# A change to a kernel

A Trainium2 kernel in raw Bass. Each change is traced through the code before it is run; then its result is given, and at the end why.

## The inputs

The reference program's inputs, by name, type and shape:

~~~text
L0_attn_x: float32 [2, 1024, 128]
L0_attn_w_qkv: float32 [384, 128]
L0_attn_w_out: float32 [128, 128]
L0_attn_b_out: float32 [128]
L0_ffn_Wg: float32 [128, 8]
L0_ffn_w1: float32 [128, 512]
L0_ffn_w2: float32 [512, 128]
L1_attn_in_proj_w: float32 [512, 128]
L1_attn_in_proj_b: float32 [512]
L1_attn_conv_w: float32 [256, 1, 4]
L1_attn_conv_b: float32 [256]
L1_attn_x_proj_w: float32 [40, 256]
L1_attn_dt_proj_w: float32 [256, 8]
L1_attn_dt_proj_b: float32 [256]
L1_attn_A_log: float32 [256, 16]
L1_attn_D_param: float32 [256]
L1_attn_out_proj_w: float32 [128, 256]
L1_attn_out_proj_b: float32 [128]
L1_ffn_w_up: float32 [512, 128]
L1_ffn_w_down: float32 [128, 512]
~~~

## The kernel

This version passes the check below. Parts that the changes do not touch are left out, as marked.

~~~python
from contextlib import ExitStack
import concourse.bass as bass
from concourse import mybir
F32 = mybir.dt.float32
BF16 = mybir.dt.bfloat16
ALU = mybir.AluOpType
ACT = mybir.ActivationFunctionType
AX = mybir.AxisListType
P = 128
CH = 512
TPC = CH // P
LN_EPS = 1e-5
RMS_EPS = 1e-8
F32_EPS = 1.1920928955078125e-07
MASKED = -1.0e30
FREE = 2
def macaron_kernel(nc, x_in, w_qkvT, w_outT, b_out, Wg, w1, w2, in_wT, in_b, conv_w, conv_b,
                   xp_wT, dt_wT, dt_b, A_log, D_param, op_wT, op_b, upT, downT, out):
    B, L, D = x_in.shape
    T = B * L
    NT = T // P
    NC = T // CH
    TPB = L // P
    E = Wg.shape[1]
    DFF = w1.shape[1]
    KB = DFF // P
    H, HD, WIN = 16, 8, 64
    JG = 4
    HPG = H // JG
    DI = in_wT.shape[1] // 2
    HV = DI // P
    DC = conv_w.shape[1]
    NS = A_log.shape[1]
    RK = dt_wT.shape[0]
# ... lines 35 to 37 left out
    with ExitStack() as ctx:
        def sb(name, shape, dt=F32):
            return ctx.enter_context(nc.sbuf_tensor(name, shape, dt))
        def sem(name):
            return ctx.enter_context(nc.semaphore(name))
# ... lines 43 to 64 left out
        identb = sb("identb", [P, P], BF16)
        ones = sb("ones", [P, P])
        mask = sb("mask", [P, NT, P], BF16)
        qmask = sb("qmask", [P, HPG])
# ... lines 69 to 97 left out
        qm = sb("qm", [P, HPG, P])
        kT = sb("kT", [P, P // 2 + P])
        ssub = sb("ssub", [P, JG, HPG * P])
        pT = sb("pT", [P, 2, HPG * P])
        smax = sb("smax", [P, H])
# ... lines 103 to 118 left out
        va = du[:, :, :].rearrange("p q (s h e) -> p q s h e", s=2, h=H)
# ... lines 120 to 124 left out
        bank = [ctx.enter_context(nc.psum_tensor(f"bank{i}", [P, 512], F32)) for i in range(4)]
        bk45 = ctx.enter_context(nc.psum_tensor("bk45", [P, 1024], F32))
        bk67 = ctx.enter_context(nc.psum_tensor("bk67", [P, 1024], F32))
        psT, psD = bk45[:, 0:512], bk45[:, 512:1024]
        psG, psQ = bk67[:, 0:512], bk67[:, 512:1024]
# ... lines 130 to 133 left out
        set_attn = sem("set_attn")
# ... lines 135 to 141 left out
        def layer_norm_semaphores(name, ternary=False):
            return {
                "stats": sem(name + "_stats"),
                "ln_step": sem(name + "_lnstep"),
                "nscale": sem(name + "_nscale") if ternary else None,
                "veps": sem(name + "_veps"),
                "rstd": sem(name + "_rstd"),
                "xn": sem(name + "_xn"),
                "xpose": sem(name + "_xpose"),
            }
        class Ffn:
            def __init__(self, name, ternary, w_up, w_down, func):
# ... lines 154 to 167 left out
                else:
                    self.logit = sem(name + "_logit")
                    self.topd = sem(name + "_topd")
                    self.tope = sem(name + "_tope")
                    self.scale = sem(name + "_scale")
        moe0 = Ffn("moe0", False, w1s, w2s, ACT.Relu)
        moe1 = Ffn("moe1", False, w1s, w2s, ACT.Relu)
        ter0 = Ffn("ter0", True, wup, wdn, ACT.Gelu)
        ter1 = Ffn("ter1", True, wup, wdn, ACT.Gelu)
        at = {k: sem("at_" + k) for k in (
            "xw", "xsh", "qkv", "qk", "v", "s", "max", "nmax", "exp",
            "rden", "p", "pt", "pts", "pvg", "pv", "cx", "op", "xupd", "ksh")} | layer_norm_semaphores("at")
        m1 = {k: sem("m1_" + k) for k in (
            "xT", "proj", "xb", "cstep", "conv", "u", "g")} | layer_norm_semaphores("m1")
# ... lines 182 to 188 left out
        def xs(tok0, n):
            return x[:, bass.ds(tok0, n)]
        carried = [0]
        def carry_wait_vector():
            carried[0] += 1
            nc.vector.tensor_copy(carrier[:, carried[0]:carried[0] + 1], half[:, 0:1])
        def stepper(eng, s, base):
            count = [0]
            def link(ins):
                count[0] += 1
                ins.then_inc(s, 1)
                eng.wait_ge(s, base + count[0])
            return link
        LN_DVE = {False: 1, True: 4}
        def ln_stats(dve, r, idx, tok0, nt, ternary):
            link = stepper(dve, r["ln_step"], idx * LN_DVE[ternary])
            for i in range(nt):
                last = nc.vector.bn_stats(stats[:, i, :], xs(tok0 + i * D, D))
            link(last)
            carry_wait_vector()
            for i in range(nt):
                last = nc.vector.bn_aggr(mv[:, i, :], stats[:, i, :])
            last.then_inc(r["stats"], 1)
        def ln_apply(dve, r, idx, tok0, nt, ternary):
            dve.wait_ge(r["rstd"], idx + 1)
            scale = powers[:, 0:nt]
            if ternary:
                link = stepper(dve, r["ln_step"], idx * LN_DVE[ternary] + 1)
                link(nc.vector.tensor_tensor(rr[:, 0:nt], powers[:, TPC:TPC + nt], powers[:, 0:nt], ALU.mult))
                carry_wait_vector()
                nc.vector.tensor_scalar(rr[:, 0:nt], rr[:, 0:nt], RMS_EPS, None, ALU.add).then_inc(r["ln_step"], 1)
                dve.wait_ge(r["ln_step"], idx * LN_DVE[ternary] + 3)
                nc.vector.reciprocal(sd[:, 0:nt], rr[:, 0:nt]).then_inc(r["ln_step"], 1)
                dve.wait_ge(r["ln_step"], idx * LN_DVE[ternary] + 4)
                scale = nscale[:, 0:nt]
                nc.vector.tensor_tensor(scale, powers[:, 0:nt], sd[:, 0:nt], ALU.mult).then_inc(r["nscale"], 1)
                dve.wait_ge(r["nscale"], idx + 1)
            if not isinstance(idx, int) or idx > 0:
                dve.wait_ge(r["xpose"], idx)
            for i in range(nt):
                last = nc.vector.tensor_scalar(xn[:, i * D:(i + 1) * D], xs(tok0 + i * D, D), mv[:, i, 0:1],
                                               scale[:, i:i + 1], ALU.subtract, ALU.mult)
            last.then_inc(r["xn"], 1)
        def ln_pool(pool, r, idx, nt, ternary):
            pool.wait_ge(r["stats"], idx + 1)
            last = nc.gpsimd.tensor_tensor(veps[:, 0:nt], mv[:, 0:nt, 1], lneps[:, 0:nt], ALU.add)
            n = nt
            if ternary:
                last = nc.gpsimd.tensor_tensor(veps[:, TPC:2 * TPC], mv[:, :, 1], zeros[:, 0:TPC], ALU.add)
                n = 2 * TPC
            last.then_inc(r["veps"], 1)
            pool.wait_ge(r["veps"], idx + 1)
            nc.gpsimd.tensor_tensor(powers[:, 0:n], veps[:, 0:n], lnpow[:, 0:n], ALU.pow).then_inc(r["rstd"], 1)
        def ffn_vector(dve, f, before, count):
            dve.wait_ge(before, count)
            def gate(c):
# ... lines 245 to 255 left out
                link(nc.vector.tensor_tensor(g12[:, :, :], tope[:, :, 0:2],
                                             gz[:, 1, :].rearrange("p (i o) -> p i o", o=1).to_broadcast([P, TPC, 2]),
                                             ALU.mult))
                link(nc.vector.tensor_tensor(gz[:, 2, :], g12[:, :, 0], g12[:, :, 1], ALU.add))
                link(nc.vector.tensor_scalar(gz[:, 3, :], gz[:, 2, :], F32_EPS, 2.0, ALU.max, ALU.mult))
                link(nc.vector.reciprocal(gz[:, 4, :], gz[:, 3, :]))
                link(nc.vector.tensor_tensor(gn[:, :, :], g12[:, :, :],
                                             gz[:, 4, :].rearrange("p (i o) -> p i o", o=1).to_broadcast([P, TPC, 2]),
                                             ALU.mult))
                nc.vector.tensor_tensor(gs[:, :], gn[:, :, 0], gn[:, :, 1], ALU.add).then_inc(f.scale, 1)
            def rms(c):
                link = stepper(dve, f.gstep, c * 2)
                dve.wait_ge(f.ssq, c + 1 + FREE)
                nc.vector.tensor_scalar(gz[:, 0, :], psG[:, 0:TPC], 1.0 / DFF, None, ALU.mult).then_inc(f.gsum, 1)
                dve.wait_ge(f.rms, c + 1)
                link(nc.vector.tensor_scalar(gz[:, 2, :], gz[:, 1, :], RMS_EPS, 2.0, ALU.add, ALU.mult))
                link(nc.vector.reciprocal(gs[:, :], gz[:, 2, :]))
            def update(c):
                dve.wait_ge(f.down, c + 1)
                if not f.ternary:
                    dve.wait_ge(f.scale, c + 1)
                for i in range(TPC):
                    at_ = c * CH + i * D
                    last = nc.vector.scalar_tensor_tensor(out=xs(at_, D), in0=psD[:, i * D:(i + 1) * D],
                                                          scalar=gs[:, i:i + 1], in1=xs(at_, D),
                                                          op0=ALU.mult, op1=ALU.add)
                last.then_inc(f.xupd, 1)
            side = rms if f.ternary else gate
            t_ = f.ternary
            ln_stats(dve, f.ln, 0, 0, TPC, t_)
# ... lines 286 to 296 left out
        def ffn_pool(pool, f):
            def squares(c):
                for k in range(KB):
                    pool.wait_ge(f.h, c * KB + k + 1)
                    if not isinstance(c, int) or c > 0:
                        pool.wait_ge(f.ssq, c + FREE)
                    nc.gpsimd.tensor_tensor(hsq[:, k, :], hT[:, k, :], hT[:, k, :], ALU.mult).then_inc(f.hsq, 1)
            def root(c):
                pool.wait_ge(f.gsum, c + 1)
                nc.gpsimd.tensor_tensor(gz[:, 1, :], gz[:, 0, :], half[:, 0:TPC], ALU.pow).then_inc(f.rms, 1)
# ... lines 307 to 318 left out
        def transposes(pe, xn_s, xpose_s, xT_s, idx):
            pe.wait_ge(xn_s, idx + 1)
            if not isinstance(idx, int) or idx > 0:
                pe.wait_ge(xT_s, idx)
            for i in range(TPC):
                last = nc.tensor.transpose(psT[:, i * P:(i + 1) * P], xn[:, i * P:(i + 1) * P], ident[:, :])
            last.then_inc(xpose_s, 1)
        def ffn_tensor(pe, f):
            def up(c):
                pe.wait_ge(f.xT, c + 1)
                if not f.ternary:
                    if not isinstance(c, int) or c > 0:
                        pe.wait_ge(f.topd, c + FREE)
                    for i in range(TPC):
                        last = nc.tensor.matmul(psG[:, i * 8:(i + 1) * 8], xT[:, i * P:(i + 1) * P], wg[:, :],
                                                start=True, stop=True)
                    last.then_inc(f.logit, 1)
                for k in range(KB):
                    nc.tensor.matmul(bank[k][:, :], f.w_up[:, k * P:(k + 1) * P], xT[:, :],
                                     start=True, stop=True).then_inc(f.up, 1)
            def down(c):
                if not isinstance(c, int) or c > 0:
                    pe.wait_ge(f.xupd, c + FREE)
                for k in range(KB):
                    pe.wait_ge(f.h, c * KB + k + 1)
                    for i in range(TPC):
                        last = nc.tensor.matmul(psD[:, i * P:(i + 1) * P], hT[:, k, i * P:(i + 1) * P],
                                                f.w_down[:, k, :], start=(k == 0 and i == 0), stop=(k == KB - 1),
                                                skip_group_check=True)
                last.then_inc(f.down, 1)
                if f.ternary:
                    for k in range(KB):
                        pe.wait_ge(f.hsq, c * KB + k + 1)
                        for i in range(TPC):
                            last = nc.tensor.matmul(psG[:, i:i + 1], hsq[:, k, i * P:(i + 1) * P], ones[:, 0:1],
                                                    start=(k == 0 and i == 0), stop=(k == KB - 1),
                                                    skip_group_check=True)
                    last.then_inc(f.ssq, 1)
            transposes(pe, f.xn, f.xpose, f.xT, 0)
            with pe.Fori(0, NC - 1) as c:
                up(c)
                transposes(pe, f.xn, f.xpose, f.xT, c + 1)
                down(c)
            up(NC - 1)
            down(NC - 1)
        def copy_xT(act, xpose_s, xT_s, used_s, used, idx):
            act.wait_ge(xpose_s, idx + 1)
            if not isinstance(idx, int) or idx > 0:
                act.wait_ge(used_s, used)
            nc.scalar.copy(xT[:, :], psT).then_inc(xT_s, 1)
        def ffn_scalar(act, f):
            def hidden(c):
                for k in range(KB):
                    act.wait_ge(f.up, c * KB + k + 1)
                    nc.scalar.activation(hT[:, k, :], bank[k][:, :], f.func).then_inc(f.h, 1)
            def gate(c):
                act.wait_ge(f.topd, c + 1 + FREE)
                nc.scalar.activation(tope[:, :, :], topd[:, :, :], ACT.Exp).then_inc(f.tope, 1)
            if f.ternary:
                nc.scalar.preload_act_table(f.func)
            copy_xT(act, f.xpose, f.xT, f.up, 0, 0)
            with act.Fori(0, NC - 1) as c:
                hidden(c)
                copy_xT(act, f.xpose, f.xT, f.up, (c + 1) * KB, c + 1)
                if not f.ternary:
                    gate(c)
            hidden(NC - 1)
            if not f.ternary:
                gate(NC - 1)
        def is_tile(t):
            return not isinstance(t, int) or 0 <= t < NT
        def after(t):
            return not isinstance(t, int) or t >= 0
        def over_tiles(eng, body):
            body(0, 0)
            body(1, 1)
            with eng.Fori(0, NT // 2 - 2) as pair:
                for q in range(2):
                    body(pair * 2 + 2 + q, q)
            for t in range(NT - 2, NT + 2):
                body(t, t % 2)
        scores_bank = [bank[0], bank[1], bank[2], bank[0]]
        def attn_vector(dve):
            dve.wait_ge(moe0.xupd, NC + FREE)
            psP = bank[3][:, P:2 * P]
            def context(t):
                dve.wait_ge(at["pv"], t + 1)
                nc.vector.tensor_copy(cxT[:, :], psD).then_inc(at["cx"], 1)
            def maxima(t, j):
                heads = slice(j * HPG, (j + 1) * HPG)
                dve.wait_ge(at["s"], t * JG + j + 1)
                nc.vector.tensor_reduce(smax[:, heads], scores_bank[j][:, :].rearrange("p (a k) -> p a k", a=HPG),
                                        AX.X, ALU.max).then_inc(at["max"], 1)
                dve.wait_ge(at["max"], t * JG + j + 1)
                nc.vector.tensor_scalar(nmax[:, heads], smax[:, heads], -1.0, None, ALU.mult).then_inc(at["nmax"], 1)
            def sums(t, j):
                heads = slice(j * HPG, (j + 1) * HPG)
                dve.wait_ge(at["exp"], t * JG + j + 1)
                nc.vector.reciprocal(rden[:, heads], den[:, heads]).then_inc(at["rden"], 1)
            def update(t):
                dve.wait_ge(at["op"], t + 1)
                nc.vector.tensor_tensor(xs(t * D, D), psP, xs(t * D, D), ALU.add).then_inc(at["xupd"], 1)
            def body(t, q):
                if after(t - 2):
                    context(t - 2)
                if is_tile(t + 1):
                    ln_stats(dve, at, t + 1, t * D + D, 1, False)
                if is_tile(t):
                    maxima(t, 0)
                if is_tile(t + 1):
                    ln_apply(dve, at, t + 1, t * D + D, 1, False)
                if is_tile(t):
                    maxima(t, 1)
                    sums(t, 0)
                if after(t - 2):
                    update(t - 2)
                if is_tile(t):
                    maxima(t, 2)
                    sums(t, 1)
                    maxima(t, 3)
                    sums(t, 2)
                    sums(t, 3)
            ln_stats(dve, at, 0, 0, 1, False)
            ln_apply(dve, at, 0, 0, 1, False)
            over_tiles(dve, body)
        def attn_pool(pool):
            ln_pool(pool, at, 0, 1, False)
            def tile(t):
                if is_tile(t + 1):
                    ln_pool(pool, at, t + 1, 1, False)
                for j in range(JG):
                    probs = ssub[:, j, :].rearrange("p (a k) -> p a k", a=HPG)
                    r = rden[:, j * HPG:(j + 1) * HPG].rearrange("p (a o) -> p a o", o=1).to_broadcast([P, HPG, P])
                    pool.wait_ge(at["rden"], t * JG + j + 1)
                    nc.gpsimd.tensor_tensor(probs, probs, r, ALU.mult).then_inc(at["p"], 1)
            with pool.Fori(0, NT - 1) as t:
                tile(t)
            tile(NT - 1)
        def attn_tensor(pe):
            psX = bank[3][:, 0:P]
            psP = bank[3][:, P:2 * P]
            psPT = [psT, psG]
            def xpose(t):
                pe.wait_ge(at["xn"], t + 1)
                if after(t - 3):
                    pe.wait_ge(at["xupd"], t - 2)
                nc.tensor.transpose(psX, xn[:, 0:P], ident[:, :]).then_inc(at["xpose"], 1)
            def qkv(t):
                pe.wait_ge(at["xw"], t + 1)
                if not isinstance(t, int) or t > 0:
                    pe.wait_ge(at["qk"], t)
                    pe.wait_ge(at["v"], t)
                for n in range(2):
                    nc.tensor.matmul(psQ[:, n * P:(n + 1) * P], wqkv[:, n * P:(n + 1) * P], xw[:, 64:64 + P],
                                     start=True, stop=True)
                for s in range(2):
                    last = nc.tensor.matmul(psQ[:, (2 + s) * P:(3 + s) * P], xw[:, 64 * s:64 * s + P],
                                            wqkv[:, 2 * P:3 * P], start=True, stop=True)
                last.then_inc(at["qkv"], 1)
            def scores(t, j0):
                if j0 == 0:
                    pe.wait_ge(at["qk"], t + 1)
                for j in (j0, j0 + 1):
                    if j == JG - 1:
                        pe.wait_ge(at["exp"], t * JG + 1)
                    elif after(t - 1):
                        pe.wait_ge(at["exp"], t * JG - (0, 2, 1)[j])
                    nc.tensor.matmul(scores_bank[j][:, :].rearrange("p (a k) -> p a k", a=HPG), identb[:, :],
                                     mask[:, bass.ds(t, 1), :].to_broadcast([P, HPG, P]),
                                     start=True, stop=False, skip_group_check=True)
                for a in range(HPG):
                    for j in (j0, j0 + 1):
                        for s in range(2):
                            last = nc.tensor.matmul(scores_bank[j][64 * s:64 * s + 64, a * P:(a + 1) * P],
                                                    qm[32 * j:32 * j + 32, a, 64 * s:64 * s + 64],
                                                    kT[32 * j:32 * j + 32, 64 * s:64 * s + P],
                                                    start=False, stop=True, skip_group_check=True)
                        if a == HPG - 1:
                            last.then_inc(at["s"], 1)
            def prob_t(t, j):
                pe.wait_ge(at["p"], t * JG + j + 1)
                if j >= 2:
                    pe.wait_ge(at["pts"], t * JG + j - 1)
                elif not isinstance(t, int) or t > 0:
                    pe.wait_ge(at["pts"], t * JG + j - 1)
                for a in range(HPG):
                    last = nc.tensor.transpose(psPT[j % 2][:, a * P:(a + 1) * P], ssub[:, j, a * P:(a + 1) * P],
                                               ident[:, :])
                last.then_inc(at["pt"], 1)
            def values(t, q, j):
                pe.wait_ge(at["pts"], t * JG + j + 1)
                if j == 0:
                    pe.wait_ge(at["v"], t + 1)
                    if after(t - 1):
                        pe.wait_ge(at["cx"], t)
                for s in range(2):
                    for a in range(HPG):
                        last = nc.tensor.matmul(psD[32 * a:32 * a + 32, j * P + 64 * s:j * P + 64 * s + 64],
                                                va[:, q, s, j * HPG + a, :],
                                                pT[:, j % 2, a * P + 64 * s:a * P + 64 * s + 64],
                                                start=True, stop=True, skip_group_check=True)
                if j == JG - 1:
                    last.then_inc(at["pv"], 1)
                else:
                    last.then_inc(at["pvg"], 1)
            def body(t, q):
                if is_tile(t - 1):
                    prob_t(t - 1, 0)
                    prob_t(t - 1, 1)
                if is_tile(t):
                    scores(t, 0)
                if after(t - 2):
                    project(t - 2)
                if is_tile(t - 1):
                    values(t - 1, 1 - q, 0)
                    prob_t(t - 1, 2)
                    values(t - 1, 1 - q, 1)
                    prob_t(t - 1, 3)
                if is_tile(t + 1):
                    xpose(t + 1)
                if is_tile(t):
                    scores(t, 2)
                if is_tile(t + 1):
                    qkv(t + 1)
                if is_tile(t - 1):
                    values(t - 1, 1 - q, 2)
                    values(t - 1, 1 - q, 3)
            def project(t):
                pe.wait_ge(at["cx"], t + 1)
                for j in range(JG):
                    nc.tensor.matmul(psP, cxT[:, j * P:(j + 1) * P], wo[:, j, :], start=(j == 0), stop=False)
                nc.tensor.matmul(psP, ones[0:1, :], bo[0:1, :], start=False, stop=True).then_inc(at["op"], 1)
            xpose(0)
            qkv(0)
            over_tiles(pe, body)
        def attn_scalar(act):
            psX = bank[3][:, 0:P]
            psPT = [psT, psG]
            def copy_x(t):
                if not isinstance(t, int) or t > 0:
                    act.wait_ge(at["qkv"], t)
                    nc.scalar.copy(xw[:, 0:64], xw[:, P:P + 64]).then_inc(at["xsh"], 1)
                    act.wait_ge(at["xsh"], t)
                act.wait_ge(at["xpose"], t + 1)
                nc.scalar.copy(xw[:, 64:64 + P], psX).then_inc(at["xw"], 1)
            def copy_qk(t):
                act.wait_ge(at["qkv"], t + 1)
                if not isinstance(t, int) or t > 0:
                    act.wait_ge(at["s"], t * JG)
                    nc.scalar.copy(kT[:, 0:64], kT[:, P:P + 64]).then_inc(at["ksh"], 1)
                for a in range(HPG):
                    nc.scalar.activation(qm[:, a, :], psQ[:, 0:P], ACT.Copy, scale=qmask[:, a:a + 1])
                if not isinstance(t, int) or t > 0:
                    act.wait_ge(at["ksh"], t)
                nc.scalar.copy(kT[:, 64:64 + P], psQ[:, P:2 * P]).then_inc(at["qk"], 1)
            def copy_v(t, q):
                act.wait_ge(at["qkv"], t + 1)
                if after(t - 2):
                    act.wait_ge(at["pv"], t - 1)
                nc.scalar.copy(va[:, q, :, :, 0:HD], psQ[:, 2 * P:4 * P].rearrange("p (s h e) -> p s h e", s=2, e=HD)
                               ).then_inc(at["v"], 1)
            def probs(t, j):
                act.wait_ge(at["nmax"], t * JG + j + 1)
                if after(t - 1):
                    act.wait_ge(at["pt"], t * JG - JG + j + 1)
                for a in range(HPG):
                    h = j * HPG + a
                    last = nc.scalar.activation(ssub[:, j, a * P:(a + 1) * P], scores_bank[j][:, a * P:(a + 1) * P],
                                                ACT.Exp, bias=nmax[:, h:h + 1], accum_out=den[:, h:h + 1])
                last.then_inc(at["exp"], 1)
            def probs_t(t, j):
                act.wait_ge(at["pt"], t * JG + j + 1)
                if j >= 2:
                    act.wait_ge(at["pvg"], t * (JG - 1) + j - 1)
                elif not isinstance(t, int) or t > 0:
                    act.wait_ge(at["pv"], t)
                nc.scalar.copy(pT[:, j % 2, :], psPT[j % 2]).then_inc(at["pts"], 1)
            def body(t, q):
                before, here, behind = is_tile(t - 1), is_tile(t), is_tile(t + 1)
                if before:
                    probs_t(t - 1, 0)
                    probs_t(t - 1, 1)
                if here:
                    probs(t, 0)
                if before:
                    probs_t(t - 1, 2)
                if here:
                    probs(t, 1)
                if before:
                    probs_t(t - 1, 3)
                if behind:
                    copy_x(t + 1)
                if here:
                    probs(t, 2)
                if behind:
                    copy_qk(t + 1)
                if here:
                    probs(t, 3)
                if behind:
                    copy_v(t + 1, 1 - q)
            copy_x(0)
            copy_qk(0)
            copy_v(0, 0)
            over_tiles(act, body)
        CPB = L // CH
        PROJ = 2 * HV
        def ssm1_vector(dve):
            dve.wait_ge(ter0.xupd, NC + FREE)
            def ln(c):
                ln_stats(dve, m1, c, c * CH, TPC, False)
                ln_apply(dve, m1, c, c * CH, TPC, False)
            def conv(c, r):
                link = stepper(dve, m1["cstep"], c * (DC - 1))
                dve.wait_ge(m1["xb"], (c + 1) * HV + FREE)
                if not isinstance(c, int) or c > 0:
                    dve.wait_ge(m1["u"], c + FREE)
                for k in range(DC):
                    for h in range(HV):
                        src = xb[:, r, h, k:k + CH]
                        if k == 0:
                            last = nc.vector.tensor_scalar(cacc[:, h, :], src, cw[:, h, k:k + 1], cb[:, h:h + 1],
                                                           ALU.mult, ALU.add)
                        else:
                            last = nc.vector.scalar_tensor_tensor(out=cacc[:, h, :], in0=src, scalar=cw[:, h, k:k + 1],
                                                                  in1=cacc[:, h, :], op0=ALU.mult, op1=ALU.add)
                    if k < DC - 1:
                        link(last)
                last.then_inc(m1["conv"], 1)
            ln(0)
            with dve.Fori(0, B - 1) as b:
                for r in range(CPB):
                    ln(b * CPB + r + 1)
                    conv(b * CPB + r, r)
            c0 = (B - 1) * CPB
            for r in range(CPB):
                if r < CPB - 1:
                    ln(c0 + r + 1)
                conv(c0 + r, r)
        def ssm1_pool(pool):
            with pool.Fori(0, NC) as c:
                ln_pool(pool, m1, c, TPC, False)
        def ssm1_tensor(pe):
            def proj(c):
                pe.wait_ge(m1["xT"], c + 1)
                if not isinstance(c, int) or c > 0:
                    pe.wait_ge(m1["xb"], c * HV + FREE)
                    pe.wait_ge(m1["g"], c + FREE)
                for k in range(PROJ):
                    nc.tensor.matmul(bank[k][:, :], win[:, k * P:(k + 1) * P], xT[:, :],
                                     start=True, stop=True).then_inc(m1["proj"], 1)
            transposes(pe, m1["xn"], m1["xpose"], m1["xT"], 0)
# ... lines 670 to 673 left out
        def ssm1_scalar(act):
            def chunk(c, r, last):
                if r > 0:
                    act.wait_ge(m1["xb"], c * HV + FREE)
                    for h in range(HV):
                        i = nc.scalar.copy(xb[:, r, h, 0:DC - 1], xb[:, r - 1, h, CH:CH + DC - 1])
                for h in range(HV):
                    act.wait_ge(m1["proj"], c * PROJ + h + 1)
                    nc.scalar.activation(xb[:, r, h, DC - 1:], bank[h][:, :], ACT.Identity,
                                         bias=bin_[:, h:h + 1]).then_inc(m1["xb"], 1)
                act.wait_ge(m1["proj"], (c + 1) * PROJ)
                for h in range(HV):
                    i = nc.scalar.activation(g[:, h, bass.ds(c * CH, CH)], bank[HV + h][:, :], ACT.Silu,
                                             bias=bin_[:, HV + h:HV + h + 1])
                i.then_inc(m1["g"], 1)
                if not last:
                    copy_xT(act, m1["xpose"], m1["xT"], m1["proj"], (c + 1) * PROJ, c + 1)
                act.wait_ge(m1["conv"], c + 1)
# ... lines 692 to 701 left out
        def ssm2_vector(dve):
            with dve.Fori(0, B) as b:
# ... lines 704 to 712 left out
                for h in range(HV):
                    for r in range(CPB):
                        last = nc.vector.tensor_scalar(delta[:, h, r * CH:(r + 1) * CH], bank[h * CPB + r][:, :],
                                                       bdt[:, h:h + 1], 0.0, ALU.add, ALU.max)
                link(last)
# ... lines 718 to 723 left out
                nc.vector.tensor_tensor(du[:, :, :], delta[:, :, :], u[:, :, bass.ds(b * L, L)],
                                        ALU.mult).then_inc(m2["delta"], 1)
                dve.wait_ge(m2["delta"], b + 1)
                carry_wait_vector()
                with dve.Fori(0, NS // 2) as pair:
                    for q in range(2):
                        k = b * NS + pair * 2 + q
                        dve.wait_ge(m2["B"], k + 1)
                        for h in range(HV):
                            dve.wait_ge(scanned[h], k + FREE)
                            nc.vector.tensor_tensor(dBu[:, h, :], bk45[:, :], du[:, h, :], ALU.mult
                                                    ).then_inc(m2["mul"], 1)
                        for h in range(HV):
# ... lines 737 to 739 left out
                            nc.vector.tensor_tensor_scan(hst[q][:, h, :], dA[q][:, h, :], dBu[:, h, :], 0.0,
                                                         ALU.mult, ALU.add).then_inc(scanned[h], 1)
                for h in range(HV):
                    dve.wait_ge(reduced[h], (b + 1) * NS + FREE)
                    for r in range(CPB):
                        last = nc.vector.tensor_tensor(hC[:, h, r * CH:(r + 1) * CH], bank[h * CPB + r][:, :],
                                                       g[:, h, bass.ds(b * L + r * CH, CH)], ALU.mult)
                last.then_inc(m2["yg"], 1)
                dve.wait_ge(m2["op"], b + 1)
                nc.vector.tensor_tensor(xs(b * L, L), bk45[:, :], xs(b * L, L), ALU.add).then_inc(m2["xupd"], 1)
        def ssm2_pool(pool):
            with pool.Fori(0, B) as b:
                with pool.Fori(0, NS // 2) as pair:
                    for q in range(2):
                        k = b * NS + pair * 2 + q
                        pool.wait_ge(m2["Cs"], k + 1 + FREE)
                        for h in range(HV):
                            pool.wait_ge(scanned[h], k + 1 + FREE)
                            pool.wait_ge(reduced[h], k + FREE)
                            nc.gpsimd.tensor_tensor(hC[:, h, :], hst[q][:, h, :], Cs[:, q, :], ALU.mult
                                                    ).then_inc(hC_done[h], 1)
        def ssm2_tensor(pe):
            pe.wait_ge(m1["u"], NC + FREE)
            with pe.Fori(0, B) as b:
                pe.wait_ge(m2["xupd"], b + FREE)
                for r in range(CPB):
                    for h in range(HV):
                        last = nc.tensor.matmul(bk45[0:KS3 + RK, r * CH:(r + 1) * CH], wx[:, h, :],
                                                u[:, h, bass.ds(b * L + r * CH, CH)], start=(h == 0), stop=(h == HV - 1))
                last.then_inc(m2["xp"], 1)
                pe.wait_ge(m2["xd"], b + 1)
                for h in range(HV):
                    for r in range(CPB):
                        last = nc.tensor.matmul(bank[h * CPB + r][:, :], wdt[KS3:KS3 + RK, h * P:(h + 1) * P],
                                                xd[KS3:KS3 + RK, r * CH:(r + 1) * CH], start=True, stop=True)
                last.then_inc(m2["dt"], 1)
                pe.wait_ge(m2["r3"], b + 1)
                pe.wait_ge(m2["delta"], b + 1)
                for h in range(HV):
                    for r in range(CPB):
                        nc.tensor.matmul(bank[h * CPB + r][:, :], diagD[:, h, :], u[:, h, bass.ds(b * L + r * CH, CH)],
                                         start=True, stop=False, skip_group_check=True)
                def spread_B(n):
                    k = b * NS + n
                    pe.wait_ge(m2["mul"], k * HV + FREE)
                    for r in range(CPB):
                        last = nc.tensor.matmul(bk45[:, r * CH:(r + 1) * CH], sel[:, n, :], s3[:, r * CH:(r + 1) * CH],
                                                start=True, stop=True)
                    last.then_inc(m2["B"], 1)
                def spread_C(n):
                    k = b * NS + n
                    pe.wait_ge(m2["Cs"], k + FREE)
                    for r in range(CPB):
                        last = nc.tensor.matmul(bk67[:, r * CH:(r + 1) * CH], sel[:, n + NS, :],
                                                s3[:, r * CH:(r + 1) * CH], start=True, stop=True)
                    last.then_inc(m2["C"], 1)
                def reduce(n, h):
                    pe.wait_ge(hC_done[h], b * NS + n + 1 + FREE)
                    for r in range(CPB):
                        last = nc.tensor.matmul(bank[h * CPB + r][:, :], ident[:, :], hC[:, h, r * CH:(r + 1) * CH],
                                                start=False, stop=True, skip_group_check=True)
                    last.then_inc(reduced[h], 1)
# ... lines 802 to 813 left out
                for t in range(TPB):
                    o = bk45[:, t * P:(t + 1) * P]
                    nc.tensor.matmul(o, ones[0:1, :], bop[0:1, :], start=True, stop=False)
                    for h in range(HV):
                        last = nc.tensor.matmul(o, hC[:, h, t * P:(t + 1) * P], wop[:, h, :],
                                                start=False, stop=(h == HV - 1))
                last.then_inc(m2["op"], 1)
        def ssm2_scalar(act):
            nc.scalar.preload_act_table_set("natural_log_exp_and_others")
            with act.Fori(0, B) as b:
                act.wait_ge(m2["xp"], b + 1)
                nc.scalar.copy(hi3[:, :], bk45[0:KS3, :])
                nc.scalar.copy(xd[KS3:KS3 + RK, :], bk45[KS3:KS3 + RK, :]).then_inc(m2["xd"], 1)
                act.wait_ge(m2["dt"], b + 1)
                for h in range(HV):
                    for r in range(CPB):
                        last = nc.scalar.activation(ea[:, h, r * CH:(r + 1) * CH], bank[h * CPB + r][:, :], ACT.Abs,
                                                    bias=bdt[:, h:h + 1])
                last.then_inc(m2["ea"], 1)
                act.wait_ge(m2["ea"], b + 1)
                nc.scalar.activation(eb[:, :, :], ea[:, :, :], ACT.Exp, scale=-1.0).then_inc(m2["eb"], 1)
                act.wait_ge(m2["eb"], b + 1)
                nc.scalar.activation(du[:, :, :], eb[:, :, :], ACT.Ln, bias=1.0).then_inc(m2["ln"], 1)
                act.wait_ge(m2["delta"], b + 1)
                with act.Fori(0, NS // 2) as pair:
                    for q in range(2):
                        n = pair * 2 + q
                        k = b * NS + n
                        for h in range(HV):
                            act.wait_ge(scanned[h], k - 1 + FREE)
                            nc.scalar.activation(dA[q][:, h, :], delta[:, h, :], ACT.Exp,
                                                 scale=aneg[:, bass.ds(n + h * NS, 1)]).then_inc(dA_done[h], 1)
                        act.wait_ge(m2["C"], k + 1)
                        for h in range(HV):
                            act.wait_ge(hC_done[h], k - 1 + FREE)
                        nc.scalar.copy(Cs[:, q, :], bk67[:, :]).then_inc(m2["Cs"], 1)
        def weights_vector(dve):
            dve.wait_ge(w_in, 16 * len(loads))
# ... lines 852 to 907 left out
        def _(pool):
            link = stepper(pool, set_pool_step, 0)
            def select(t, op, fill, base, pattern, mult):
                link(nc.gpsimd.affine_select(out=t, in_=t, compare_op=op, fill=fill, base=base, pattern=pattern,
                                             channel_multiplier=mult))
# ... lines 913 to 937 left out
            link(nc.gpsimd.memset(kT[:, :], 0.0))
            nc.gpsimd.memset(va[:, :, :, :, :], 1.0).then_inc(set_attn, 1)
            attn_pool(pool)
            link(nc.gpsimd.memset(xb[:, :, :, :], 0.0))
# ... lines 942 to 953 left out
        def _(act):
# ... lines 955 to 959 left out
            nc.scalar.activation(aneg[:, :], alog[:, :], ACT.Exp).then_inc(set_act, 1)
            act.wait_ge(set_attn, 1)
            attn_scalar(act)
            ffn_scalar(act, moe1)
# ... lines 964 to 969 left out
        def _(dve):
            dve.wait_ge(set_pool, 1)
            ffn_vector(dve, moe0, x_inp, 16 * NC)
            weights_vector(dve)
            attn_vector(dve)
            ffn_vector(dve, moe1, at["xupd"], NT)
            ffn_vector(dve, ter0, moe1.xupd, NC + FREE)
            ssm1_vector(dve)
            ssm2_vector(dve)
            ffn_vector(dve, ter1, m2["xupd"], B + FREE)
        @block.tensor
        def _(pe):
# ... lines 982 to 984 left out
            pe.wait_ge(set_dve_step, 1)
            nc.tensor.matmul(psG[:, 0:2], ones[:, :], asum[:, :], start=True, stop=True).then_inc(set_pe, 1)
            pe.wait_ge(set_dve, 1)
            pe.wait_ge(w_in, 16 * len(loads))
            pe.wait_ge(set_attn, 1)
            attn_tensor(pe)
            ffn_tensor(pe, moe1)
# ... lines 992 to 996 left out
def kernel(**inputs):
# ... lines 998 to 1001 left out
    def turned(name):
        return _np.ascontiguousarray(_np.asarray(inputs[name]).T)
    def plain(name):
        return _np.ascontiguousarray(inputs[name])
    def columns(name):
        return _np.ascontiguousarray(_np.asarray(inputs[name]).reshape(-1, P).T)
# ... lines 1008 to 1020 left out
    args = [nc.dram_tensor(f"in_{n}_dram", a.shape, _mybir.dt.from_np(a.dtype), kind="ExternalInput").ap()
            for n, a in ins]
    x0 = ins[0][1]
    args.append(nc.dram_tensor("out_dram", x0.shape, _mybir.dt.from_np(x0.dtype), kind="ExternalOutput").ap())
# ... lines 1025 to 1028 left out
~~~

## The check

Each version is built for the chip and then run in the instruction-level simulator with its race detector on. The run must end, and the outputs must be finite and agree with the reference within bounds. A version can fail by a data race, a semaphore race, a deadlock, NaN or inf, wrong values, a read of memory that it has not written, or a refusal by the build. The simulator fills memory that was never written with NaN and refuses most reads of bytes that still belong to an earlier tile.

## Change 1, to the kernel above

~~~diff
--- before.py
+++ after.py
@@ -397,17 +397,16 @@
                     body(pair * 2 + 2 + q, q)
             for t in range(NT - 2, NT + 2):
                 body(t, t % 2)
-        scores_bank = [bank[0], bank[1], bank[2], bank[0]]
+        psX, psP = psQ[:, 0:P], psQ[:, P:2 * P]
         def attn_vector(dve):
             dve.wait_ge(moe0.xupd, NC + FREE)
-            psP = bank[3][:, P:2 * P]
             def context(t):
                 dve.wait_ge(at["pv"], t + 1)
                 nc.vector.tensor_copy(cxT[:, :], psD).then_inc(at["cx"], 1)
             def maxima(t, j):
                 heads = slice(j * HPG, (j + 1) * HPG)
                 dve.wait_ge(at["s"], t * JG + j + 1)
-                nc.vector.tensor_reduce(smax[:, heads], scores_bank[j][:, :].rearrange("p (a k) -> p a k", a=HPG),
+                nc.vector.tensor_reduce(smax[:, heads], bank[j][:, :].rearrange("p (a k) -> p a k", a=HPG),
                                         AX.X, ALU.max).then_inc(at["max"], 1)
                 dve.wait_ge(at["max"], t * JG + j + 1)
                 nc.vector.tensor_scalar(nmax[:, heads], smax[:, heads], -1.0, None, ALU.mult).then_inc(at["nmax"], 1)
@@ -415,6 +414,21 @@
                 heads = slice(j * HPG, (j + 1) * HPG)
                 dve.wait_ge(at["exp"], t * JG + j + 1)
                 nc.vector.reciprocal(rden[:, heads], den[:, heads]).then_inc(at["rden"], 1)
+            def copy_qk(t):
+                dve.wait_ge(at["qkv"], t + 1)
+                if after(t - 1):
+                    dve.wait_ge(at["s"], t * JG)
+                    nc.vector.tensor_copy(kT[:, 0:64], kT[:, P:P + 64]).then_inc(at["ksh"], 1)
+                for a in range(HPG):
+                    nc.vector.tensor_scalar(qm[:, a, :], psQ[:, 0:P], qmask[:, a:a + 1], None, ALU.mult)
+                if after(t - 1):
+                    dve.wait_ge(at["ksh"], t)
+                nc.vector.tensor_copy(kT[:, 64:64 + P], psQ[:, P:2 * P]).then_inc(at["qk"], 1)
+            def copy_v(t, q):
+                if after(t - 2):
+                    dve.wait_ge(at["pv"], t - 1)
+                nc.vector.tensor_copy(va[:, q, :, :, 0:HD], psQ[:, 2 * P:4 * P].rearrange(
+                    "p (s h e) -> p s h e", s=2, e=HD)).then_inc(at["v"], 1)
             def update(t):
                 dve.wait_ge(at["op"], t + 1)
                 nc.vector.tensor_tensor(xs(t * D, D), psP, xs(t * D, D), ALU.add).then_inc(at["xupd"], 1)
@@ -436,10 +450,18 @@
                     maxima(t, 2)
                     sums(t, 1)
                     maxima(t, 3)
+                if is_tile(t + 1):
+                    copy_qk(t + 1)
+                if is_tile(t):
                     sums(t, 2)
                     sums(t, 3)
+                if is_tile(t + 1):
+                    copy_v(t + 1, 1 - q)
             ln_stats(dve, at, 0, 0, 1, False)
             ln_apply(dve, at, 0, 0, 1, False)
+            dve.wait_ge(set_attn, 1)
+            copy_qk(0)
+            copy_v(0, 0)
             over_tiles(dve, body)
         def attn_pool(pool):
             ln_pool(pool, at, 0, 1, False)
@@ -455,19 +477,19 @@
                 tile(t)
             tile(NT - 1)
         def attn_tensor(pe):
-            psX = bank[3][:, 0:P]
-            psP = bank[3][:, P:2 * P]
             psPT = [psT, psG]
+            def bank_free(t):
+                if after(t - 1):
+                    pe.wait_ge(at["qk"], t)
+                    pe.wait_ge(at["v"], t)
             def xpose(t):
                 pe.wait_ge(at["xn"], t + 1)
                 if after(t - 3):
                     pe.wait_ge(at["xupd"], t - 2)
+                bank_free(t)
                 nc.tensor.transpose(psX, xn[:, 0:P], ident[:, :]).then_inc(at["xpose"], 1)
             def qkv(t):
                 pe.wait_ge(at["xw"], t + 1)
-                if not isinstance(t, int) or t > 0:
-                    pe.wait_ge(at["qk"], t)
-                    pe.wait_ge(at["v"], t)
                 for n in range(2):
                     nc.tensor.matmul(psQ[:, n * P:(n + 1) * P], wqkv[:, n * P:(n + 1) * P], xw[:, 64:64 + P],
                                      start=True, stop=True)
@@ -479,17 +501,15 @@
                 if j0 == 0:
                     pe.wait_ge(at["qk"], t + 1)
                 for j in (j0, j0 + 1):
-                    if j == JG - 1:
-                        pe.wait_ge(at["exp"], t * JG + 1)
-                    elif after(t - 1):
-                        pe.wait_ge(at["exp"], t * JG - (0, 2, 1)[j])
-                    nc.tensor.matmul(scores_bank[j][:, :].rearrange("p (a k) -> p a k", a=HPG), identb[:, :],
+                    if after(t - 1):
+                        pe.wait_ge(at["exp"], t * JG - JG + j + 1)
+                    nc.tensor.matmul(bank[j][:, :].rearrange("p (a k) -> p a k", a=HPG), identb[:, :],
                                      mask[:, bass.ds(t, 1), :].to_broadcast([P, HPG, P]),
                                      start=True, stop=False, skip_group_check=True)
                 for a in range(HPG):
                     for j in (j0, j0 + 1):
                         for s in range(2):
-                            last = nc.tensor.matmul(scores_bank[j][64 * s:64 * s + 64, a * P:(a + 1) * P],
+                            last = nc.tensor.matmul(bank[j][64 * s:64 * s + 64, a * P:(a + 1) * P],
                                                     qm[32 * j:32 * j + 32, a, 64 * s:64 * s + 64],
                                                     kT[32 * j:32 * j + 32, 64 * s:64 * s + P],
                                                     start=False, stop=True, skip_group_check=True)
@@ -545,6 +565,7 @@
                     values(t - 1, 1 - q, 3)
             def project(t):
                 pe.wait_ge(at["cx"], t + 1)
+                bank_free(min(t + 3, NT) if isinstance(t, int) else t + 3)
                 for j in range(JG):
                     nc.tensor.matmul(psP, cxT[:, j * P:(j + 1) * P], wo[:, j, :], start=(j == 0), stop=False)
                 nc.tensor.matmul(psP, ones[0:1, :], bo[0:1, :], start=False, stop=True).then_inc(at["op"], 1)
@@ -552,7 +573,6 @@
             qkv(0)
             over_tiles(pe, body)
         def attn_scalar(act):
-            psX = bank[3][:, 0:P]
             psPT = [psT, psG]
             def copy_x(t):
                 if not isinstance(t, int) or t > 0:
@@ -561,29 +581,13 @@
                     act.wait_ge(at["xsh"], t)
                 act.wait_ge(at["xpose"], t + 1)
                 nc.scalar.copy(xw[:, 64:64 + P], psX).then_inc(at["xw"], 1)
-            def copy_qk(t):
-                act.wait_ge(at["qkv"], t + 1)
-                if not isinstance(t, int) or t > 0:
-                    act.wait_ge(at["s"], t * JG)
-                    nc.scalar.copy(kT[:, 0:64], kT[:, P:P + 64]).then_inc(at["ksh"], 1)
-                for a in range(HPG):
-                    nc.scalar.activation(qm[:, a, :], psQ[:, 0:P], ACT.Copy, scale=qmask[:, a:a + 1])
-                if not isinstance(t, int) or t > 0:
-                    act.wait_ge(at["ksh"], t)
-                nc.scalar.copy(kT[:, 64:64 + P], psQ[:, P:2 * P]).then_inc(at["qk"], 1)
-            def copy_v(t, q):
-                act.wait_ge(at["qkv"], t + 1)
-                if after(t - 2):
-                    act.wait_ge(at["pv"], t - 1)
-                nc.scalar.copy(va[:, q, :, :, 0:HD], psQ[:, 2 * P:4 * P].rearrange("p (s h e) -> p s h e", s=2, e=HD)
-                               ).then_inc(at["v"], 1)
             def probs(t, j):
                 act.wait_ge(at["nmax"], t * JG + j + 1)
                 if after(t - 1):
                     act.wait_ge(at["pt"], t * JG - JG + j + 1)
                 for a in range(HPG):
                     h = j * HPG + a
-                    last = nc.scalar.activation(ssub[:, j, a * P:(a + 1) * P], scores_bank[j][:, a * P:(a + 1) * P],
+                    last = nc.scalar.activation(ssub[:, j, a * P:(a + 1) * P], bank[j][:, a * P:(a + 1) * P],
                                                 ACT.Exp, bias=nmax[:, h:h + 1], accum_out=den[:, h:h + 1])
                 last.then_inc(at["exp"], 1)
             def probs_t(t, j):
@@ -610,15 +614,9 @@
                     copy_x(t + 1)
                 if here:
                     probs(t, 2)
-                if behind:
-                    copy_qk(t + 1)
                 if here:
                     probs(t, 3)
-                if behind:
-                    copy_v(t + 1, 1 - q)
             copy_x(0)
-            copy_qk(0)
-            copy_v(0, 0)
             over_tiles(act, body)
         CPB = L // CH
         PROJ = 2 * HV
~~~

### Trace

1. Hunks in order.
 - psX and psP move from `bank[3]` to columns 0:128 and 128:256 of psQ (second bank of bk67).
 - `maxima` reads `bank[j]`, so j=3 uses bank 3 instead of bank 0.
 - DVE gains `copy_qk` and `copy_v` (kT, qm, va; semaphores qkv, s, ksh, qk, pv, v).
 - DVE `body` calls them for t+1 after `maxima(t, 3)` and after `sums(t, 3)`. The prologue adds `dve.wait_ge(set_attn, 1)` and the tile 0 copies.
 - PE gains `bank_free` (qk, v), called in `xpose`; `qkv` loses those waits.
 - `scores` waits on exp at `t * JG - JG + j + 1` and writes `bank[j]`.
 - `project` calls `bank_free(min(t + 3, NT) ...)`.
 - ACT loses its two copies; `probs` reads `bank[j]`.

2. Who uses psQ, in PE order for body t: `project(t-2)` writes psP, `xpose(t+1)` writes psX, `qkv(t+1)` writes all four blocks. Readers: DVE `update(t-2)`, ACT `copy_x(t+1)`, DVE `copy_qk(t+1)` and `copy_v(t+1)`. The Trainium skill's PSUM page makes any two engines in one bank and quadrant at once an error, reads included, so every adjacent pair needs an order, not only overlapping columns.

3. `project(t-2)` against the copies of tile t. `bank_free(t+1)` waits for qk >= t+1 and v >= t+1. The tile t copies raise qk and v to t+1. In body 2: project(0) waits for 3, and copies 0, 1, 2 give 3. In body NT-1: project(NT-3) waits for NT, reached by tile NT-1. In bodies NT and NT+1, min clamps to NT. No wait exceeds the total. ACT's read of psX for tile t ended before, since `qkv(t)` waited for xw >= t+1.

4. `project(t-2)` against `update(t-3)`: `xpose(t)` in the previous body waited for xupd >= t-2, the count update(t-3) gives. Does the tail keep this? Body NT-1 has no xpose(NT). There project(NT-2) waits for cx >= NT-1, set by `context(NT-2)`, which DVE issues after `update(NT-3)`. The VectorE page says a next op does not start until the pipe empties, though as a start gap, not a visibility fence; here the hazard is a finished PSUM read. The PSUM page calls the VectorE queue strict FIFO. The context copy also consumes psD and increments at its own completion, so the earlier read lies behind it. The same holds for project(NT-1) through context(NT-1). Closed on the cx wait.

5. `xpose(t+1)` against `update(t-2)`: its condition is `after(t-2)`, its wait xupd >= t-1, exactly update(t-2). Body 2: xpose(3) waits for xupd 1, given by update(0). In bodies 0 and 1 no project has run. `bank_free(t+1)` covers the tile t copies; xpose(0) skips it rightly, xpose(1) waits for 1 and 1.

6. ACT `copy_x(t+1)` reads psX after xpose >= t+2. Could DVE be in psQ then? Its earlier reads finished before xpose(t+1) by step 5, and its next is `copy_qk(t+1)` after qkv >= t+2. `qkv(t+1)` waits for xw >= t+2, so ACT is out. The waits removed from `qkv` now stand in the same tile's xpose, earlier on the same queue.

7. Does sharing the bank break accumulation? `project` starts at j=0 and its remaining matmuls follow with no other psQ write between. The qkv matmuls each start and stop alone, and clearing bits leaves the earlier blocks' data. The psP sum is not interrupted.

8. Scores banks. scores(t) needs exp >= 4t-4+j+1, which is probs(t-1, j); for t=1, j=3 this is 4. `maxima` read the bank before nmax allowed probs. At t=0 bank 3 last served moe0; PE `down` waits for f.h of k=3, the ACT read. After attention, moe1 writes bank 3 only after prob_t(NT-1, 3), which follows p, rden and exp. Row tiles 2 and 3 now target banks 2 and 3, so they do not share one.

9. kT on DVE. copy_qk(t+1) waits for s >= 4(t+1): all scores(t) reads are done. Does the shift read of `kT[:, P:P + 64]`, a same-engine read after write, have a semaphore? The VectorE page warns that drain alone is not enough. scores(t) waited for qk >= t+1 and raised s, so the wait carries it. The next write of 64:192 overlaps the shift's source 128:192; `dve.wait_ge(at["ksh"], t)` closes it, count 1 at tile 1, NT-1 at the last. Shift source and destination do not overlap.

10. qm: the old readers ended by the same s wait. Four `tensor_scalar` writes carry no increment; the later kT copy carries qk in the same FIFO and reads none of them. Operands are a PSUM tensor, an SBUF [P,1] scalar and fp32 SBUF output: legal, with one PSUM tensor each. The qmask writer is in omitted lines; the printed DVE code waits for set_pool and now set_attn.

11. va: `copy_v(t)` waits for pv >= t-1, the end of values(t-2) on the same q. It lacks a qkv wait, but copy_qk(t) passed that just before. First use: pool's kT memset is linked, and the va memset raises set_attn, awaited before copy_qk(0). q: 0 in the prologue, then 1-q, matching `values(t-1, 1-q)`.

12. Is there a cycle? Prologue: PE xpose(0), ACT copy_x(0), PE qkv(0), DVE copies. DVE has already issued ln_apply(0), and set_attn precedes attn_pool. Body t: project(t-2) needs v >= t+1 from the end of DVE body t-1, whose copy_v(t) needs pv >= t-1, issued in PE body t-1. xpose(t+1) needs update(t-2), which needs exp(t, 0); PE has already issued scores(t, 0) and prob_t(t-1, 0) and (t-1, 1). copy_qk(t+1) follows maxima(t, 3); PE issues scores(t, 2) then qkv(t+1), and ACT does copy_x before probs(t, 2), so neither waits for DVE's copy. copy_v(t+1) needs pv >= t; values(t-1, 3) needs only pts. sums(t, 2) behind copy_qk needs exp, which ACT gives freely. No cycle, middle or tail; body NT-1 makes no copies.

13. ACT after the removals. Did another instruction lean on the lost waits? `probs` has nmax and pt, `probs_t` has pt with pvg or pv, and `copy_x` has qkv, which orders its xw shift after its own earlier write through xw and PE. den is rewritten only after pt(t-1, j), which follows p and rden. Each stands alone.

14. Semaphore counts: ksh, qk and v each have one incrementing engine, now DVE, one increment per tile (ksh from tile 1). No wait can be met by a foreign increment.

15. Weighing: no fault is found in the printed lines. The riskiest access is `project(t-2)` writing psP inside the bank that DVE's tile t copies read, closed by `bank_free(min(t + 3, NT) ...)`. Next is xpose(t+1) after update(t-2), closed by `pe.wait_ge(at["xupd"], t - 2)`. The remaining doubt is the tail of step 4 and the unseen qmask line. The forecast is that the version passes.

Verdict before the run: it passes the check (chance of passing: 88 in 100).

### Result

The version passed the check.

## Why change 1 passed

A near version failed with a data race:

~~~text
PsumBankConflict: PSUM bank conflict (core 0): Activation READ(bk67) and the earlier DVE READ(bk67) both use PSUM bank 7, partitions 0-31, and nothing orders them: the earlier instruction is DVE instruction #146 and engine Activation is only synchronized with DVE instructions through #141.
Prior Instruction I-1443 : DVE TensorCopy out=[dt.float32@kT_set+64:[[192, 128], [1, 128]]] in=[dt.float32@bk67_set+640:[[1024, 128], [1, 128]]]  update:S[at_qk]++1
Current Instruction I-555 : ACT TensorCopy wait:S[at_qkv]>=1 out=[dt.float32@du_set:[[2048, 128], [32, 32], [1, 8]]] in=[dt.float32@bk67_set+768:[[1024, 128], [1, 256]]]  update:S[at_v]++1
~~~

From that version to this one:

~~~diff
--- before.py
+++ after.py
@@ -425,4 +425,9 @@
                     dve.wait_ge(at["ksh"], t)
                 nc.vector.tensor_copy(kT[:, 64:64 + P], psQ[:, P:2 * P]).then_inc(at["qk"], 1)
+            def copy_v(t, q):
+                if after(t - 2):
+                    dve.wait_ge(at["pv"], t - 1)
+                nc.vector.tensor_copy(va[:, q, :, :, 0:HD], psQ[:, 2 * P:4 * P].rearrange(
+                    "p (s h e) -> p s h e", s=2, e=HD)).then_inc(at["v"], 1)
             def update(t):
                 dve.wait_ge(at["op"], t + 1)
@@ -451,8 +456,11 @@
                     sums(t, 2)
                     sums(t, 3)
+                if is_tile(t + 1):
+                    copy_v(t + 1, 1 - q)
             ln_stats(dve, at, 0, 0, 1, False)
             ln_apply(dve, at, 0, 0, 1, False)
             dve.wait_ge(set_attn, 1)
             copy_qk(0)
+            copy_v(0, 0)
             over_tiles(dve, body)
         def attn_pool(pool):
@@ -574,10 +582,4 @@
                 act.wait_ge(at["xpose"], t + 1)
                 nc.scalar.copy(xw[:, 64:64 + P], psX).then_inc(at["xw"], 1)
-            def copy_v(t, q):
-                act.wait_ge(at["qkv"], t + 1)
-                if after(t - 2):
-                    act.wait_ge(at["pv"], t - 1)
-                nc.scalar.copy(va[:, q, :, :, 0:HD], psQ[:, 2 * P:4 * P].rearrange("p (s h e) -> p s h e", s=2, e=HD)
-                               ).then_inc(at["v"], 1)
             def probs(t, j):
                 act.wait_ge(at["nmax"], t * JG + j + 1)
@@ -615,8 +617,5 @@
                 if here:
                     probs(t, 3)
-                if behind:
-                    copy_v(t + 1, 1 - q)
             copy_x(0)
-            copy_v(0, 0)
             over_tiles(act, body)
         CPB = L // CH
~~~

The easiest break is inside bank 7. psX, psP and the four qkv blocks now share psQ, and the PSUM page makes any two engines in one bank and quadrant a collision, reads included.

The near version shows one such pair. DVE ran `copy_qk` and ACT ran `copy_v`, and both were released by the same count, at_qkv >= 1. The message names them: the DVE TensorCopy reads bk67+640 (k block, update at_qk) and the ACT TensorCopy reads bk67+768 (v blocks, update at_v). ACT was synchronized with DVE only through #141, short of #146. The columns are disjoint; the bank is not.

Here `nc.vector.tensor_copy(va[:, q, :, :, 0:HD], psQ[:, 2 * P:4 * P]...` puts both copies on the DVE queue, so between `qkv` and PE's next write into psQ only DVE reads it. Before the change both stood on ACT, which protected them equally.

The other parties are held apart by counts. `bank_free` makes PE wait for qk and v before `xpose` and `project`; `pe.wait_ge(at["xupd"], t - 2)` puts `xpose` after `update`; `qkv` waits for xw, so ACT's psX read is over. In the tail, `project` waits for cx, which DVE raises after the earlier `update`.

The collision rule comes from both page and message. Neither version was run on a chip (not run).

The trace in hindsight. The forecast was right. Steps 2 to 6 decided it, pairing every user of psQ with a wait. They did not state that keeping `copy_qk` and `copy_v` on one engine is itself the protection, which is what the near run tests; step 11 only notes that `copy_qk` had passed the qkv wait.

Step 4 has one false word: after "Body NT-1 has no xpose(NT)" it says "There project(NT-2) waits for cx >= NT-1". Body t projects t-2, so that call is in body NT; body NT-1 runs project(NT-3). The count NT-1 and the conclusion hold.

The pass settles, for the simulator, the tail order of step 4 and the qmask writer, which step 10 left to omitted lines.

To carry over. When PSUM copies move between engines, check that all readers released by one semaphore count in one bank stay on one engine or are ordered, even when they only read disjoint columns.
